# Raw-Bass two-layer GAT plus MoE-FFN kernel: second-layer weight fold, overflow-loop guards and cross-engine ordering in the fused FFN phase

A Trainium2 kernel in raw Bass, reviewed for correctness before it was run.

## The reference

~~~python
import numpy as np
import jax
import jax.numpy as jnp
def _softmax(x, axis=-1):
    return jax.nn.softmax(x, axis=axis)
def _gelu(x):
    return jax.nn.gelu(x, approximate=True)
def _silu(x):
    return jax.nn.silu(x)
def _sigmoid(x):
    return jax.nn.sigmoid(x)
def _layernorm(x, axis=-1, eps=1e-05):
    m = jnp.mean(x, axis=axis, keepdims=True)
    v = jnp.var(x, axis=axis, keepdims=True)
    return (x - m) / jnp.sqrt(v + eps)
def _scatter_add(tgt, idx, src, axis=0):
    return tgt.at[idx].add(src)
def _segment_sum(src, seg, n):
    return jax.ops.segment_sum(src, seg, n)
kernel_name = 'mk_gnn_ffn_d1_gnn_r32_015cac'
def setup_inputs(seed: int=0):
    np.random.seed(seed)
    _w = jnp.asarray
    def _rec_inputs():
        import jax
        import jax.numpy as jnp
        _gk = jax.random.key(seed)
        x = -8.776e-05 + 1 * jax.random.normal(jax.random.fold_in(_gk, 1), (10000, 512), jnp.float32)
        src = jax.random.randint(jax.random.fold_in(_gk, 2), (10000,), 0, 10000, jnp.int32)
        dst = jax.random.randint(jax.random.fold_in(_gk, 3), (10000,), 0, 10000, jnp.int32)
        _o = jnp.argsort(dst, stable=True)
        src = src[_o]
        dst = dst[_o]
        return (x, src, dst)
    x, src, dst = _rec_inputs()
    def _L0_gnn_setup():
        import jax, jax.numpy as jnp
        import numpy as np
        N = 10000
        E = 5000
        H = 4
        C = 256
        D_IN = 512
        D_OUT = 512
        NEG_SLOPE = 0.2
        def gat_conv(x, src, dst, W, a_src, a_dst, bias):
            n = x.shape[0]
            h = (x @ W).reshape(n, H, C)
            al_s = jnp.einsum('nhc,hc->nh', h, a_src)
            al_d = jnp.einsum('nhc,hc->nh', h, a_dst)
            e = jax.nn.leaky_relu(al_s[src] + al_d[dst], NEG_SLOPE)
            emax = jax.ops.segment_max(e, dst, num_segments=n)
            w = jnp.exp(e - emax[dst])
            denom = jax.ops.segment_sum(w, dst, num_segments=n)
            alpha = w / denom[dst]
            out = jax.ops.segment_sum(h[src] * alpha[:, :, None], dst, num_segments=n)
            return out.reshape(n, H * C) + bias
        key = jax.random.key(seed)
        ks = jax.random.split(key, 13)
        s = 0.05
        return {'x': jax.random.normal(ks[0], (N, D_IN), jnp.float32), 'edge_index': jax.random.randint(ks[1], (2, E), 0, N, dtype=jnp.int32), 'W1': jax.random.normal(ks[2], (D_IN, H * C), jnp.float32) * s, 'a_src1': jax.random.normal(ks[3], (H, C), jnp.float32) * s, 'a_dst1': jax.random.normal(ks[4], (H, C), jnp.float32) * s, 'b1': jnp.zeros((H * C,), jnp.float32), 'W2': jax.random.normal(ks[5], (H * C, H * C), jnp.float32) * s, 'a_src2': jax.random.normal(ks[6], (H, C), jnp.float32) * s, 'a_dst2': jax.random.normal(ks[7], (H, C), jnp.float32) * s, 'b2': jnp.zeros((H * C,), jnp.float32), 'Wfc': jax.random.normal(ks[8], (H * C, D_OUT), jnp.float32) * s, 'bfc': jnp.zeros((D_OUT,), jnp.float32)}
    _L0_gnn_all = _L0_gnn_setup()
    _L0_gnn_in = {k: v for k, v in _L0_gnn_all.items() if k in ('W1', 'a_src1', 'a_dst1', 'b1', 'W2', 'a_src2', 'a_dst2', 'b2', 'Wfc', 'bfc')}
    del _L0_gnn_all
    def _L0_ffn_setup():
        import jax, jax.numpy as jnp
        import numpy as np
        K = 2
        key = jax.random.key(seed)
        ks = jax.random.split(key, 6)
        B, T, d, E, dff = (2, 64, 512, 8, 64)
        x = jax.random.normal(ks[0], (B, T, d), dtype=jnp.float32)
        Wg = jax.random.normal(ks[1], (d, E), dtype=jnp.float32) * 0.02
        W1 = jax.random.normal(ks[2], (E, d, dff), dtype=jnp.float32) * 0.02
        b1 = jnp.zeros((E, dff), dtype=jnp.float32)
        W2 = jax.random.normal(ks[3], (E, dff, d), dtype=jnp.float32) * 0.02
        b2 = jnp.zeros((E, d), dtype=jnp.float32)
        return {'x': x, 'Wg': Wg, 'W1': W1, 'b1': b1, 'W2': W2, 'b2': b2}
    _L0_ffn_all = _L0_ffn_setup()
    _L0_ffn_in = {k: v for k, v in _L0_ffn_all.items() if k in ('Wg', 'W1', 'b1', 'W2', 'b2')}
    del _L0_ffn_all
    return {'x': x, 'src': src, 'dst': dst, 'L0_gnn_W1': _L0_gnn_in['W1'], 'L0_gnn_a_src1': _L0_gnn_in['a_src1'], 'L0_gnn_a_dst1': _L0_gnn_in['a_dst1'], 'L0_gnn_b1': _L0_gnn_in['b1'], 'L0_gnn_W2': _L0_gnn_in['W2'], 'L0_gnn_a_src2': _L0_gnn_in['a_src2'], 'L0_gnn_a_dst2': _L0_gnn_in['a_dst2'], 'L0_gnn_b2': _L0_gnn_in['b2'], 'L0_gnn_Wfc': _L0_gnn_in['Wfc'], 'L0_gnn_bfc': _L0_gnn_in['bfc'], 'L0_ffn_Wg': _L0_ffn_in['Wg'], 'L0_ffn_W1': _L0_ffn_in['W1'], 'L0_ffn_b1': _L0_ffn_in['b1'], 'L0_ffn_W2': _L0_ffn_in['W2'], 'L0_ffn_b2': _L0_ffn_in['b2']}
def reference(x, src, dst, L0_gnn_W1, L0_gnn_a_src1, L0_gnn_a_dst1, L0_gnn_b1, L0_gnn_W2, L0_gnn_a_src2, L0_gnn_a_dst2, L0_gnn_b2, L0_gnn_Wfc, L0_gnn_bfc, L0_ffn_Wg, L0_ffn_W1, L0_ffn_b1, L0_ffn_W2, L0_ffn_b2):
    import jax
    import jax.numpy as jnp
    def _L0_gnn_ref(x, edge_index, W1, a_src1, a_dst1, b1, W2, a_src2, a_dst2, b2, Wfc, bfc):
        import jax, jax.numpy as jnp
        import numpy as np
        N = 10000
        E = 5000
        H = 4
        C = 256
        D_IN = 512
        D_OUT = 512
        NEG_SLOPE = 0.2
        def gat_conv(x, src, dst, W, a_src, a_dst, bias):
            n = x.shape[0]
            h = (x @ W).reshape(n, H, C)
            al_s = jnp.einsum('nhc,hc->nh', h, a_src)
            al_d = jnp.einsum('nhc,hc->nh', h, a_dst)
            e = jax.nn.leaky_relu(al_s[src] + al_d[dst], NEG_SLOPE)
            emax = jax.ops.segment_max(e, dst, num_segments=n)
            w = jnp.exp(e - emax[dst])
            denom = jax.ops.segment_sum(w, dst, num_segments=n)
            alpha = w / denom[dst]
            out = jax.ops.segment_sum(h[src] * alpha[:, :, None], dst, num_segments=n)
            return out.reshape(n, H * C) + bias
        loop = jnp.arange(N, dtype=edge_index.dtype)
        src = jnp.concatenate([edge_index[0], loop])
        dst = jnp.concatenate([edge_index[1], loop])
        h = jax.nn.relu(gat_conv(x, src, dst, W1, a_src1, a_dst1, b1))
        h = jax.nn.relu(gat_conv(h, src, dst, W2, a_src2, a_dst2, b2))
        return h @ Wfc + bfc
    def _L0_ffn_ref(x, Wg, W1, b1, W2, b2):
        import jax, jax.numpy as jnp
        import numpy as np
        K = 2
        logits = jnp.einsum('btd,de->bte', x, Wg)
        probs = jax.nn.softmax(logits, axis=-1)
        top_p, _top_i = jax.lax.top_k(probs, K)
        top_p = top_p / jnp.sum(top_p, axis=-1, keepdims=True)
        b2_sum = jnp.sum(b2, axis=0)
        out = jnp.zeros_like(x)
        for i in range(K):
            w_in = x * top_p[..., i:i + 1]
            h = jax.nn.gelu(jnp.einsum('btd,edf->ebtf', w_in, W1) + b1[:, None, None, :], approximate=False)
            out = out + jnp.einsum('ebtf,efd->btd', h, W2) + b2_sum
        return out
    edge_index = jnp.stack([src, dst])
    x = x + _L0_gnn_ref(_layernorm(x, axis=-1), edge_index, L0_gnn_W1, L0_gnn_a_src1, L0_gnn_a_dst1, L0_gnn_b1, L0_gnn_W2, L0_gnn_a_src2, L0_gnn_a_dst2, L0_gnn_b2, L0_gnn_Wfc, L0_gnn_bfc)
    x = x + _L0_ffn_ref(_layernorm(x, axis=-1)[None], L0_ffn_Wg, L0_ffn_W1, L0_ffn_b1, L0_ffn_W2, L0_ffn_b2)[0]
    return x
_drawn_inputs = setup_inputs
def setup_inputs(seed=0):
    import zlib
    import numpy as np
    out = dict(_drawn_inputs(seed))
    spreads = {'L0_gnn_b1': (0.0, 0.1),
     'L0_gnn_b2': (0.0, 0.1),
     'L0_gnn_bfc': (0.0, 0.1),
     'L0_ffn_b1': (0.0, 0.267),
     'L0_ffn_b2': (0.0, 0.1)}
    factors = {'L0_gnn_a_dst2': 2.943, 'L0_ffn_Wg': 8.0}
    for name, (base, spread) in spreads.items():
        noise = np.random.default_rng([zlib.crc32(name.encode()), seed]).standard_normal(out[name].shape)
        drawn = base * np.exp(spread * noise) if base else spread * noise
        out[name] = jnp.asarray(drawn.astype(out[name].dtype))
    for name, factor in factors.items():
        out[name] = (out[name] * factor).astype(out[name].dtype)
    return out
~~~

## The kernel before

This version deadlocked:

~~~text
DeadlockException: Deadlock detected!
simulate(): machine quiescent with 5 timeline(s) still parked — deadlock:
  core 0 I-1444: parked on SemWait { wait: SyncWait { sync_type: semaphore, id: 106, ant_name: Some("fold2"), wait_mode: sem_ge_imm, wait_value: Some(64), wait_reg: None }, receive_overhead_ns: 12 }
  core 0 I-149: parked on SemWait { wait: SyncWait { sync_type: semaphore, id: 139, ant_name: Some("cleared"), wait_mode: sem_ge_imm, wait_value: Some(1), wait_reg: None }, receive_overhead_ns: 0 }
  core 0 I-3788: parked on SemWait { wait: SyncWait { sync_type: semaphore, id: 135, ant_name: Some("gathered00"), wait_mode: sem_ge_imm, wait_value: Some(16), wait_reg: None }, receive_overhead_ns: 11 }
  core 0 I-386: parked on SemWait { wait: SyncWait { sync_type: semaphore, id: 106, ant_name: Some("fold2"), wait_mode: sem_ge_imm, wait_value: Some(64), wait_reg: None }, receive_overhead_ns: 8 }
  core 0 I-6805: parked on SemWait { wait: SyncWait { sync_type: semaphore, id: 139, ant_name: Some("cleared"), wait_mode: sem_ge_imm, wait_value: Some(1), wait_reg: None }, receive_overhead_ns: 4 }
  The program has branches, so an instruction said to be still to come may never run.
  Core 0: PE is stuck at I-1444 (TensorLoad, kernel.py:494): fold2 (Sem106) is 0 and must be >= 64. Nothing found on this core adds to it.
  Core 0: PL is stuck at I-386 (EventSemaphore, just before kernel.py:334): fold2 (Sem106) is 0 and must be >= 64. Nothing found on this core adds to it.
[cut]
~~~

Parts that the change does not touch are left out, as marked.

~~~python
from contextlib import ExitStack
from types import SimpleNamespace
import concourse.bass as bass
from concourse import mybir
F32 = mybir.dt.float32
BF16 = mybir.dt.bfloat16
I32 = mybir.dt.int32
U32 = mybir.dt.uint32
ALU = mybir.AluOpType
ACT = mybir.ActivationFunctionType
AX = mybir.AxisListType
ds = bass.ds
P = 128
EPS = 1e-5
SLOPE = 0.2
BIG = 1e30
NODES = 125
HEADS = 4
OVMUL = 16384
def first(tile_half, u):
    return SimpleNamespace(t=tile_half * 2 + u, h=tile_half, u=u)
def after(s):
# ... lines 23 to 27 left out
def is_zero(t):
    return isinstance(t, int) and t == 0
def wait(eng, sem, value):
    if not isinstance(value, int) or value > 0:
        eng.wait_ge(sem, value)
def gnn_ffn_kernel(nc, x, src, dst, w1, as1, ad1, b1, w2, as2, ad2, b2, wfc, bfc, wg, f1, fb1, f2, fb2, out):
    N, D = x.shape
    E = src.shape[0]
    HC = w1.shape[1]
    C = HC // HEADS
    EX, _, DFF = f1.shape
    FF = EX * DFF
    TILES = N // NODES
    HALF = TILES // 2
    EC = E // NODES
    KD, KH, KF = D // P, HC // P, FF // P
    ROW = HC + 2 * HEADS
    MAIN = 2 * TILES
    SLOTS = MAIN + (E // P + 2)
    ROWS = TILES * P
    DUMMY = 1 << 20
    WC_LOADS = 16 * (EX + 6)
    assert N % NODES == 0 and E % NODES == 0 and TILES % 2 == 0 and SLOTS % 2 == 0
    table1 = nc.dram_tensor("table1", (ROWS, ROW), F32, kind="Internal").ap()
    table2 = nc.dram_tensor("table2", (ROWS, ROW), F32, kind="Internal").ap()
    slots_dram = nc.dram_tensor("slots", (P * SLOTS, 2), I32, kind="Internal").ap()
    ctx = ExitStack()
    with ctx:
        def sb(name, shape, dt=F32, to=ctx):
            return to.enter_context(nc.sbuf_tensor(name, shape, dt))
        def sem(name):
            return ctx.enter_context(nc.semaphore(name))
        bank = [ctx.enter_context(nc.psum_tensor(f"bank{i}", [P, 512], F32)) for i in range(8)]
# ... lines 61 to 111 left out
        G = [sb(f"G{u}", [P, 2, ROW]) for u in range(2)]
        H = [sb(f"H{u}", [P, ROW]) for u in range(2)]
        GO = sb("GO", [P, ROW])
        gidx = [sb(f"gidx{u}", [P, 2], I32) for u in range(2)]
        goidx = sb("goidx", [P, 1], I32)
        OH = sb("OH", [P, 2, P])
        NM = sb("NM", [P, 2, P])
        AM = sb("AM", [P, 2, HEADS, P])
# ... lines 120 to 124 left out
        S = sb("S", [P, 2, HEADS, P])
# ... lines 126 to 169 left out
        (index_staged, onehot, nomatch, masked, maskedT, onehotT, onehotT_copied, edge_max, node_max, lgt_sum,
         shift_ready, self_logit, self_weight, edge_rhs, edge_logit, edge_weight, scatter_ready, aggregated, den_done,
         den_total, den_inv, self_scale, self_scaled, mix_done, mixedT, relu_done) = (sem(n) for n in (
             "index_staged", "onehot", "nomatch", "masked", "maskedT", "onehotT", "onehotT_copied", "edge_max",
             "node_max", "lgt_sum", "shift_ready", "self_logit", "self_weight", "edge_rhs", "edge_logit",
             "edge_weight", "scatter_ready", "aggregated", "den_done", "den_total", "den_inv", "self_scale",
             "self_scaled", "mix_done", "mixedT", "relu_done"))
        (ov_staged, ov_in, ov1_masked, ov1_dve, ov1_T, ov1_max, ov2_onehot, ov2_T, ov2_copied, ov2_rhs, ov2_logit,
         ov2_weight, ov2_scatter, ov2_agg, ov2_den) = (sem(n) for n in (
             "ov_staged", "ov_in", "ov1_masked", "ov1_dve", "ov1_T", "ov1_max", "ov2_onehot", "ov2_T", "ov2_copied",
             "ov2_rhs", "ov2_logit", "ov2_weight", "ov2_scatter", "ov2_agg", "ov2_den"))
        dense_done, h2_lo, h2_hi = sem("dense_done"), sem("h2_lo"), sem("h2_hi")
        stored2 = [sem(f"stored2_{u}") for u in range(2)]
        xc_in = [sem(f"xc_in{u}") for u in range(2)]
        out_stored = [sem(f"out_stored{u}") for u in range(2)]
        (fc_done, c_x2, c_stats, c_xn, c_xT, c_xTc, gate_done, f1_done, c_top, c_exp, c_prob, ffn_in, gelu_done,
         gsum_done, c_gT, gT_copied, f2_done, out_sum) = (sem(n) for n in (
             "fc_done", "c_x2", "c_stats", "c_xn", "c_xT", "c_xTc", "gate_done", "f1_done", "c_top", "c_exp",
             "c_prob", "ffn_in", "gelu_done", "gsum_done", "c_gT", "gT_copied", "f2_done", "out_sum"))
        def phase_tile(s, phase):
            return SimpleNamespace(t=s.t, h=s.h, u=s.u, T=s.t + TILES * phase, TH=s.h + HALF * phase, phase=phase)
        def early(eng, value):
            return value if isinstance(value, int) else eng.snap(eng.to_reg(value))
        def alone(eng, sem, value):
            eng.wait_ge(consts, 1)
            eng.wait_ge(sem, value)
        def overflow(eng, s, total):
            a = eng.value_load(ov_start[0:1, ds(s.t, 1)], min_val=0, max_val=SLOTS - MAIN)
            b = eng.value_load(ov_start[0:1, ds(s.t + 1, 1)], min_val=0, max_val=SLOTS - MAIN)
            return a, b, (total if s.phase else 0)
        def over_tiles(eng, body):
            body(first(0, 0), True)
            body(first(0, 1), True)
            with eng.Fori(1, HALF - 1) as it:
                body(first(it, 0), True)
                body(first(it, 1), True)
            body(first(HALF - 1, 0), True)
            body(first(HALF - 1, 1), False)
        with nc.Block() as block:
            @block.sync
            def _(sp):
                sp.dma_start(dst_i[0:NODES, :], dst.rearrange("(p c) -> p c", c=EC)).then_inc(edges_in, 16)
                sp.dma_start(src_i[0:NODES, :], src.rearrange("(p c) -> p c", c=EC)).then_inc(edges_in, 16)
# ... lines 213 to 216 left out
                for i, a in enumerate((as1, ad1, as2, ad2)):
                    sp.dma_start(a_bc[:, i, :], a.rearrange("h c -> (h c)").partition_broadcast(P)).then_inc(w1_in, 16)
                sp.dma_start(w2_sb[:, :, :], w2.rearrange("(k p) n -> p k n", p=P)).then_inc(w2_in, 16)
                for to, of in ((b1_bc, b1), (b2_bc, b2)):
                    sp.dma_start(to[:, :], of.partition_broadcast(P)).then_inc(w2_in, 16)
                sp.dma_start(wfc_sb[:, :, :], wfc.rearrange("(k p) n -> p k n", p=P)).then_inc(wc_in, 16)
                for e in range(EX):
# ... lines 224 to 291 left out
            def _(pool):
# ... lines 293 to 315 left out
                with pool.Fori(0, EC // 4) as it:
# ... lines 317 to 322 left out
                    for i in range(4):
                        pool.indirect_dma_start(
                            out=slots_dram, out_offset=bass.IndirectOffsetOnAxis(ap=idx_st[0:NODES, i:i + 1], axis=0),
                            in_=pair_st[0:NODES, i, :], in_offset=None).then_inc(scattered[i], 16)
                for i in range(4):
                    pool.wait_ge(scattered[i], 16 * (EC // 4))
                pool.wait_ge(fold2, KH * 8)
                pool.wait_ge(h1_done, TILES)
                for u in range(2):
# ... lines 332 to 340 left out
                def gather(s, table):
                    counted = early(pool, s.T + 1)
                    pool.tensor_copy(gidx[s.u][:, :], slot_meta[:, ds(2 * s.t, 2), 0]).then_inc(index_staged, 1)
                    alone(pool, index_staged, counted)
                    for c in range(2):
                        pool.indirect_dma_start(
                            out=G[s.u][:, c, :], out_offset=None, in_=table,
                            in_offset=bass.IndirectOffsetOnAxis(ap=gidx[s.u][:, c:c + 1], axis=0),
                            bounds_check=ROWS - 1, oob_is_err=False).then_inc(gathered[s.u][c], 16)
                def gather_overflow(s, table):
                    a, b, off = overflow(pool, s, total)
                    def one(g, nth):
                        counted = early(pool, nth + 1)
                        pool.tensor_copy(goidx[:, :], slot_meta[:, ds(g + MAIN, 1), 0]).then_inc(ov_staged, 1)
                        alone(pool, ov_staged, counted)
                        pool.indirect_dma_start(
                            out=GO[:, :], out_offset=None, in_=table,
                            in_offset=bass.IndirectOffsetOnAxis(ap=goidx[:, 0:1], axis=0),
                            bounds_check=ROWS - 1, oob_is_err=False).then_inc(ov_in, 16)
                    with pool.Fori(a, b) as g:
                        alone(pool, ov2_agg, a + off)
                        pool.wait_ge(ov1_masked, g + off)
                        one(g, a + g + off * 2)
                    with pool.Fori(a, b) as g:
                        alone(pool, ov1_masked, b + off)
                        pool.wait_ge(ov2_agg, g + off)
                        one(g, b + g + off * 2)
                for phase, table, stored in ((0, table1, stored1), (1, table2, stored2)):
                    for u in range(2):
                        pool.wait_ge(stored[u], 16 * HALF)
                    if phase:
                        pool.wait_ge(aggregated, TILES)
                    for u in range(2):
                        gather(phase_tile(first(0, u), phase), table)
                    def body(s, more):
                        s = phase_tile(s, phase)
                        gather_overflow(s, table)
                        if more:
                            pool.wait_ge(aggregated, s.T + 1)
                            gather(phase_tile(SimpleNamespace(t=s.t + 2, h=s.h + 1, u=s.u), phase), table)
                    with pool.Fori(0, HALF - 1) as it:
                        body(first(it, 0), True)
                        body(first(it, 1), True)
# ... lines 384 to 386 left out
            def _(pe):
# ... lines 388 to 390 left out
                pe.matmul(bank[7][:, 128:128 + TILES], ones[0:NODES, :], count_pt[0:NODES, :],
                          start=True, stop=True).then_inc(pl_base, 1)
                pe.wait_ge(fold1, KD * 8)
                pe.wait_ge(w1_in, 16 * 5)
                def turn(s):
# ... lines 396 to 400 left out
                def product(s):
                    pe.wait_ge(xTa_copied, s.t + 1)
                    wait(pe, h1_lo, s.t - 1)
                    wait(pe, h1_hi, 2 * s.t - 2)
                    for k in range(KD):
                        lhs = xTa[s.u][:, k, :]
                        for half in range(2):
                            pe.matmul(bank[2 + 2 * s.u + half][:, :], lhs, w1_sb[:, k, half * 512:(half + 1) * 512],
                                      start=(k == 0), stop=(k == KD - 1))
                        ins = pe.matmul(bank[6 + s.u][:, 256:264], lhs, v1_sb[:, k, :], start=(k == 0),
                                        stop=(k == KD - 1))
                    ins.then_inc(h1_done, 1)
                pe.wait_ge(placed, 1)
# ... lines 414 to 418 left out
                over_tiles(pe, a_body)
                def turn_masked(s):
                    pe.wait_ge(masked, s.T + 1)
                    wait(pe, relu_done, 2 * s.T)
                    for c in range(2):
                        for h in range(HEADS):
                            ins = pe.transpose(bank[c][:, h * P:(h + 1) * P], AM[:, c, h, :], ident[:, :])
                    ins.then_inc(maskedT, 1)
                    for c in range(2):
                        ins = pe.transpose(ohT_ps[:, c, :], OH[:, c, :], ident[:, :])
                    ins.then_inc(onehotT, 1)
                    a, b, off = overflow(pe, s, total)
                    with pe.Fori(a, b) as g:
                        pe.wait_ge(ov1_masked, g + off + 1)
                        for h in range(HEADS):
                            ins = pe.transpose(bank[0][:, h * P:(h + 1) * P], AMo[:, h, :], ident[:, :])
                        ins.then_inc(ov1_T, 1)
                def target_values(s):
                    pe.wait_ge(shift_ready, 2 * s.T + 2)
                    pe.wait_ge(onehotT_copied, s.T + 1)
                    for c in range(2):
                        ins = pe.matmul(edge_ps[:, c, :], ohT[:, c, :], rhs8, start=True, stop=True)
                    ins.then_inc(edge_rhs, 1)
                def aggregate(s):
                    pe.wait_ge(scatter_ready, s.T + 1)
                    for c in range(2):
                        for h in range(HEADS):
                            ins = pe.matmul(bank[3 + h // 2][:, (h % 2) * C:(h % 2 + 1) * C], S[:, c, h, :],
                                            G[s.u][:, c, h * C:(h + 1) * C], start=(c == 0 and h % 2 == 0),
                                            stop=True, skip_group_check=True)
                    ins.then_inc(aggregated, 1)
                    for c in range(2):
                        ins = pe.matmul(den_ps, OH[:, c, :], w[:, c, :], start=(c == 0), stop=(c == 1))
                    ins.then_inc(den_done, 1)
                    a, b, off = overflow(pe, s, total)
                    with pe.Fori(a, b) as g:
                        pe.wait_ge(ov2_onehot, g + off + 1)
                        pe.transpose(ohT_o_ps, OHo[:, :], ident[:, :]).then_inc(ov2_T, 1)
                        pe.wait_ge(ov2_copied, g + off + 1)
                        pe.matmul(edge_o_ps, ohTo[:, :], rhs8, start=True, stop=True).then_inc(ov2_rhs, 1)
                        pe.wait_ge(ov2_scatter, g + off + 1)
                        for h in range(HEADS):
                            pe.matmul(bank[3 + h // 2][:, (h % 2) * C:(h % 2 + 1) * C], So[:, h, :],
                                      GO[:, h * C:(h + 1) * C], start=False, stop=True, skip_group_check=True)
                        pe.matmul(den_o_ps, OHo[:, :], wo, start=True, stop=True).then_inc(ov2_agg, 1)
                def turn_mixed(s):
                    for half in range(2):
                        pe.wait_ge(mix_done, 4 * s.T + 2 + 2 * half)
# ... lines 467 to 470 left out
                def dense(s, ks):
# ... lines 472 to 475 left out
                    for k in ks:
                        for half in range(2):
                            pe.matmul(bank[5 + half][:, :], hT[:, k, :], w2_sb[:, k, half * 512:(half + 1) * 512],
                                      start=(k == 0), stop=(k == KH - 1), skip_group_check=True)
                        ins = pe.matmul(bank[7][:, 0:8], hT[:, k, :], v2_sb[:, k, :], start=(k == 0),
                                        stop=(k == KH - 1), skip_group_check=True)
                    if ks[-1] == KH - 1:
# ... lines 483 to 490 left out
                pe.wait_ge(ov_ready, 1)
                pe.wait_ge(w2_in, 16 * 3)
                pe.wait_ge(fold2, KH * 8)
                total = pe.snap(pe.value_load(ov_start[0:1, TILES:TILES + 1], min_val=0, max_val=SLOTS - MAIN))
                prepare(phase_tile(first(0, 0), 0))
# ... lines 496 to 521 left out
                def c_body(s, more):
# ... lines 523 to 527 left out
                    wait(pe, gT_copied, s.t)
                    for k in range(KH):
                        ins = pe.matmul(bank[5][:, :], hT[:, k, :], wfc_sb[:, k, :], start=(k == 0), stop=(k == KH - 1))
                    ins.then_inc(fc_done, 1)
                    if more:
                        target_values(n)
                    if not is_zero(s.t):
                        ffn_out(before(s))
                    pe.wait_ge(c_xn, s.t + 1)
                    for k in range(KD):
                        ins = pe.transpose(bank[5][:, k * P:(k + 1) * P], xn2[:, k * P:(k + 1) * P], ident[:, :])
                    ins.then_inc(c_xT, 1)
                    pe.wait_ge(c_xTc, s.t + 1)
                    for k in range(KD):
                        ins = pe.matmul(gate_ps, xT2[:, k, :], wg_sb[:, k, :], start=(k == 0), stop=(k == KD - 1))
                    ins.then_inc(gate_done, 1)
                    for k in range(KD):
                        ins = pe.matmul(bank[6][:, :], xT2[:, k, :], f1_sb[:, k, :], start=(k == 0), stop=(k == KD - 1))
                    ins.then_inc(f1_done, 1)
                    if more:
                        aggregate(n)
                    pe.wait_ge(gsum_done, s.t + 1)
                    for k in range(KF):
                        ins = pe.transpose(bank[5][:, k * P:(k + 1) * P], gsum[:, k * P:(k + 1) * P], ident[:, :])
                    ins.then_inc(c_gT, 1)
                    if more:
                        turn_mixed(n)
                over_tiles(pe, c_body)
                ffn_out(first(HALF - 1, 1))
            @block.vector
            def _(v):
                pl = SimpleNamespace(n=0)
                def step(ins):
# ... lines 561 to 571 left out
                def split(node, tile, rest, tmp_i):
                    step(v.tensor_scalar(tmp_i, node, 1.0 / NODES, None, ALU.mult))
                    settle()
                    step(v.tensor_copy(tile, tmp_i))
# ... lines 576 to 578 left out
                    step(v.tensor_scalar(e(9), rest, 0.0, None, ALU.is_lt))
                    step(v.tensor_scalar(e(8), rest, float(NODES), None, ALU.is_ge))
                    settle()
                    step(v.tensor_tensor(tile, tile, e(9), ALU.subtract))
                    settle()
                    step(v.tensor_tensor(tile, tile, e(8), ALU.add))
                    settle()
                    step(v.scalar_tensor_tensor(rest, tile, -float(NODES), node, ALU.mult, ALU.add))
                    settle()
                split(e(0), e(2), e(3), ei[0:n_, 0, :])
                split(e(1), e(4), e(5), ei[0:n_, 1, :])
                step(v.scalar_tensor_tensor(pairs[0:n_, :, 0], e(4), float(P), e(5), ALU.mult, ALU.add))
                step(v.tensor_copy(pairs[0:n_, :, 1], e(3)))
                full = [n_, EC, TILES]
                step(v.tensor_tensor(onehot_t[0:n_, :, :], e(2).unsqueeze(2).to_broadcast(full),
                                     iota_tile[0:n_, :].unsqueeze(1).to_broadcast(full), ALU.is_equal))
                settle()
                v.tensor_reduce(count_pt[0:n_, :], onehot_t[0:n_, :, :].rearrange("p c t -> p t c"), AX.X,
                                ALU.add).then_inc(count_done, 1)
                full = [n_, EC, EC]
                step(v.tensor_tensor(same[0:n_, :, :], e(2).unsqueeze(2).to_broadcast(full),
                                     e(2).unsqueeze(1).to_broadcast(full), ALU.is_equal))
                settle()
                step(v.tensor_tensor(same[0:n_, :, :], same[0:n_, :, :], earlier[0:n_, :, :], ALU.mult))
                settle()
                step(v.tensor_reduce(e(6), same[0:n_, :, :], AX.X, ALU.add))
                v.wait_ge(pl_base, 1)
                step(v.tensor_scalar(base_t[:, 0, :], bank[7][:, 128:128 + TILES], -float(P + 1), None, ALU.add))
                settle()
                step(v.tensor_copy(ov_i[:, 0, :], base_t[:, 0, :]))
                settle()
                step(v.tensor_scalar(ov_i[:, 1, :], ov_i[:, 0, :], 7, None, ALU.arith_shift_right))
                settle()
                step(v.tensor_scalar(base_t[:, 1, :], ov_i[:, 1, :], 0.0, None, ALU.max))
                settle()
                step(v.tensor_copy(scan[:, 0, :], base_t[:, 1, :]))
                settle()
                cur, d = 0, 1
                while d < TILES:
                    step(v.tensor_copy(scan[:, 1 - cur, 0:d], scan[:, cur, 0:d]))
                    step(v.tensor_tensor(scan[:, 1 - cur, d:TILES], scan[:, cur, d:TILES],
                                         scan[:, cur, 0:TILES - d], ALU.add))
                    settle()
                    cur, d = 1 - cur, 2 * d
                step(v.memset(ov_start[0:1, :], 0))
                settle()
                v.tensor_copy(ov_start[0:1, 1:TILES + 1], scan[0:1, cur, :]).then_inc(ov_ready, 1)
                step(v.tensor_tensor(base_t[:, 2, :], scan[:, cur, :], base_t[:, 1, :], ALU.subtract))
                for to, what in ((7, bank[7][0:n_, 0:TILES]), (8, base_t[0:n_, 2, :])):
                    settle()
                    full = [n_, EC, TILES]
                    step(v.tensor_copy(base_t[0:n_, 0, :], what))
                    settle()
                    hi_i, lo_f, hi_f = ov_i[0:n_, 0, :], base_t[0:n_, 0, :], base_t[0:n_, 1, :]
                    step(v.tensor_copy(hi_i, lo_f))
                    settle()
                    step(v.tensor_scalar(ov_i[0:n_, 1, :], hi_i, 7, None, ALU.arith_shift_right))
                    settle()
                    step(v.tensor_copy(hi_f, ov_i[0:n_, 1, :]))
                    settle()
                    step(v.scalar_tensor_tensor(lo_f, hi_f, -128.0, lo_f, ALU.mult, ALU.add))
# ... lines 640 to 658 left out
                step(v.scalar_tensor_tensor(e(7), e(2), -2.0, e(8), ALU.mult, ALU.add))
                step(v.tensor_scalar(e(5), e(0), 2.0, None, ALU.is_ge))
                step(v.scalar_tensor_tensor(e(4), e(2), 2.0, e(0), ALU.mult, ALU.add))
                settle()
                step(v.tensor_scalar(e(7), e(7), float(MAIN - 2), None, ALU.add))
                settle()
                step(v.tensor_tensor(e(7), e(7), e(5), ALU.mult))
                settle()
                step(v.tensor_tensor(e(4), e(4), e(7), ALU.add))
                settle()
                v.scalar_tensor_tensor(slot_idx[0:n_, :], e(1), float(SLOTS), e(4), ALU.mult,
                                       ALU.add).then_inc(placed, 1)
                v.wait_ge(placed, 1)
                v.tensor_copy(e(0), e(1)).then_inc(placed, 1)
                def fold(w_sb, k_all, v_sb, which, done):
                    for k in range(k_all):
                        for j in range(2):
                            for h in range(HEADS):
                                i = (k * 2 + j) * HEADS + h
                                wait(v, done, i)
                                v.tensor_tensor_reduce(
                                    fold_out[:, :], w_sb[:, k, h * C:(h + 1) * C],
                                    a_bc[:, which + j, h * C:(h + 1) * C], 1.0, 0.0, ALU.mult, ALU.add,
                                    v_sb[:, k, j * HEADS + h:j * HEADS + h + 1]).then_inc(done, 1)
                v.wait_ge(w1_in, 16 * 5)
                fold(w1_sb, KD, v1_sb, 0, fold1)
                def inverse_root(stat, sem_, n):
                    a, y, t = stat[:, 7:8], stat[:, 8:9], stat[:, 9:10]
                    ops = [lambda: v.tensor_scalar(a, a, EPS, None, ALU.add),
                           lambda: v.tensor_scalar(t.bitcast(I32), a.bitcast(I32), 1, None, ALU.arith_shift_right),
                           lambda: v.tensor_scalar(y.bitcast(I32), t.bitcast(I32), -1.0, float(0x5f3759df),
                                                   ALU.mult, ALU.add)]
                    ops += [lambda: v.scalar_tensor_tensor(t, y, a, y, ALU.mult, ALU.mult),
                            lambda: v.tensor_scalar(t, t, -0.5, 1.5, ALU.mult, ALU.add),
                            lambda: v.tensor_tensor(y, y, t, ALU.mult)] * 3
                    for i, op in enumerate(ops):
                        op().then_inc(sem_, 1)
                        v.wait_ge(sem_, n + i + 1)
                def normalise(xt, xn, stat, sem_, n, done):
                    counted = early(v, n + 1)
                    v.bn_stats(stat[:, 0:6], xt).then_inc(sem_, 1)
                    alone(v, sem_, counted)
                    v.bn_aggr(stat[:, 6:8], stat[:, 0:6]).then_inc(sem_, 1)
                    v.wait_ge(sem_, n + 2)
# ... lines 703 to 741 left out
                                    ALU.add).then_inc(masked, 1)
                def maximum(s):
                    a, b, off = overflow(v, s, total)
                    v.wait_ge(maskedT, s.T + 1)
                    for c in range(2):
                        v.tensor_reduce(mx2[:, c, :],
                                        bank[c][:, :].rearrange("p (h e) -> p h e", h=HEADS), AX.X,
                                        ALU.max).then_inc(edge_max, 1)
                    v.wait_ge(edge_max, 3 * s.T + 2)
                    counted = early(v, 3 * s.T + 3)
                    v.tensor_tensor(mx, mx2[:, 0, :], mx2[:, 1, :], ALU.max).then_inc(edge_max, 1)
                    alone(v, edge_max, counted)
                    with v.Fori(a, b) as g:
                        v.wait_ge(ov_in, (a + g + off * 2 + 1) * 16)
                        mask_overflow(g, off, 1)
                        v.wait_ge(ov1_T, g + off + 1)
                        v.tensor_reduce(mxo, bank[0][:, :].rearrange("p (h e) -> p h e", h=HEADS), AX.X,
                                        ALU.max).then_inc(ov1_max, 1)
                        v.wait_ge(ov1_max, (g + off) * 2 + 1)
                        v.tensor_tensor(mx, mx, mxo, ALU.max).then_inc(ov1_max, 1)
                        v.wait_ge(ov1_max, (g + off) * 2 + 2)
                    v.wait_ge(self_in[s.u], 16 * s.TH + 16)
                    als, ald = al_src(H[s.u]), al_dst(H[s.u])
                    v.tensor_tensor(mx, mx, als, ALU.max).then_inc(node_max, 1)
                    v.wait_ge(node_max, s.T + 1)
                    v.tensor_tensor(lsum, mx, ald, ALU.add).then_inc(lgt_sum, 1)
                    v.wait_ge(lgt_sum, s.T + 1)
                    v.tensor_copy(rhs8[:, 0:4], ald).then_inc(shift_ready, 1)
                    v.scalar_tensor_tensor(rhs8[:, 4:8], lsum, SLOPE, lsum, ALU.mult, ALU.max).then_inc(shift_ready, 1)
                    v.tensor_tensor(selfz, als, ald, ALU.add).then_inc(self_logit, 1)
                    v.wait_ge(self_logit, 3 * s.T + 1)
                    v.scalar_tensor_tensor(selfz, selfz, SLOPE, selfz, ALU.mult, ALU.max).then_inc(self_logit, 1)
                    v.wait_ge(self_logit, 3 * s.T + 2)
                    v.wait_ge(shift_ready, 2 * s.T + 2)
# ... lines 776 to 788 left out
                def logits(zt, als, per_target, sem_, n):
                    v.tensor_tensor(zt, als, per_target[0], ALU.add).then_inc(sem_, 1)
                    v.wait_ge(sem_, n + 1)
                    v.scalar_tensor_tensor(zt, zt, SLOPE, zt, ALU.mult, ALU.max).then_inc(sem_, 1)
                    v.wait_ge(sem_, n + 2)
                    v.tensor_tensor(zt, zt, per_target[1], ALU.subtract).then_inc(sem_, 1)
                    v.wait_ge(sem_, n + 3)
                    v.tensor_scalar(zt, zt, 0.0, None, ALU.min).then_inc(sem_, 1)
                def scatter(s):
                    v.wait_ge(edge_rhs, s.T + 1)
                    logits(z, G[s.u][:, :, HC:HC + HEADS], (edge_ps[:, :, 0:4], edge_ps[:, :, 4:8]), edge_logit, 4 * s.T)
                    v.wait_ge(edge_weight, s.T + 1)
                    full = [P, 2, HEADS, P]
                    v.tensor_tensor(S[:, :, :, :], OH[:, :, :].unsqueeze(2).to_broadcast(full),
                                    w.unsqueeze(3).to_broadcast(full), ALU.mult).then_inc(scatter_ready, 1)
                def mix(s, bias):
                    a, b, off = overflow(v, s, total)
                    v.wait_ge(den_done, s.T + 1)
                    v.wait_ge(self_weight, s.T + 1)
                    counted = early(v, s.T + 1)
                    v.tensor_tensor(dsum, den_ps, wself, ALU.add).then_inc(den_total, 1)
                    alone(v, den_total, counted)
                    with v.Fori(a, b) as g:
                        v.wait_ge(ov_in, (b + g + off * 2 + 1) * 16)
                        mask_overflow(g, off, 2)
                        v.wait_ge(ov2_T, g + off + 1)
                        v.tensor_copy(ohTo[:, :], ohT_o_ps).then_inc(ov2_copied, 1)
                        v.wait_ge(ov2_rhs, g + off + 1)
                        logits(zo, al_src(GO), (edge_o_ps[:, 0:4], edge_o_ps[:, 4:8]), ov2_logit, (g + off) * 4)
                        v.wait_ge(ov2_weight, g + off + 1)
                        full = [P, HEADS, P]
                        v.tensor_tensor(So[:, :, :], OHo[:, :].unsqueeze(1).to_broadcast(full),
                                        wo.unsqueeze(2).to_broadcast(full), ALU.mult).then_inc(ov2_scatter, 1)
                        v.wait_ge(ov2_agg, g + off + 1)
                        v.tensor_tensor(dsum, dsum, den_o_ps, ALU.add).then_inc(ov2_den, 1)
# ... lines 824 to 858 left out
                v.wait_ge(fb2_sum, 1)
                v.tensor_scalar(fb2_twice[:, :], bank[7][:, :], 2.0, None, ALU.mult).then_inc(c_const, 1)
                v.wait_ge(c_const, 1)
                prepare(phase_tile(first(0, 0), 1), b2_bc)
# ... lines 863 to 869 left out
                def c_body(s, more):
# ... lines 871 to 884 left out
                    alone(v, gate_done, s.t + 1)
                    v.max(m8, gate_ps).then_inc(c_top, 1)
                    v.wait_ge(c_top, 2 * s.t + 1)
                    v.tensor_scalar(nmax, m8[:, 0:1], -1.0, None, ALU.mult).then_inc(c_top, 1)
                    v.wait_ge(c_exp, s.t + 1)
                    v.reciprocal(rsum, esum).then_inc(c_prob, 1)
                    v.wait_ge(c_prob, 5 * s.t + 1)
                    v.tensor_scalar(e8, e8, rsum, None, ALU.mult).then_inc(c_prob, 1)
                    v.wait_ge(c_prob, 5 * s.t + 2)
                    v.tensor_tensor(s2, e8[:, 0:1], e8[:, 1:2], ALU.add).then_inc(c_prob, 1)
                    v.wait_ge(c_prob, 5 * s.t + 3)
                    v.reciprocal(s2, s2).then_inc(c_prob, 1)
                    v.wait_ge(c_prob, 5 * s.t + 4)
                    v.tensor_scalar(p2, e8[:, 0:2], s2, None, ALU.mult).then_inc(c_prob, 1)
                    v.wait_ge(c_prob, 5 * s.t + 5)
                    v.wait_ge(f1_done, s.t + 1)
# ... lines 901 to 912 left out
            def _(act):
# ... lines 914 to 925 left out
                act.wait_ge(ov_ready, 1)
                act.wait_ge(cleared, 1)
                total = act.snap(act.value_load(ov_start[0:1, TILES:TILES + 1], min_val=0, max_val=SLOTS - MAIN))
                def spread(s):
                    act.wait_ge(onehotT, s.T + 1)
                    act.copy(ohT[:, :, :].rearrange("p c e -> p (c e)"), small[:, 0:256]).then_inc(onehotT_copied, 1)
                    act.wait_ge(self_logit, 3 * s.T + 3)
                    act.activation(wself, selfz, ACT.Exp).then_inc(self_weight, 1)
                def weigh(s):
                    act.wait_ge(edge_logit, 4 * s.T + 4)
                    act.activation(w, z, ACT.Exp).then_inc(edge_weight, 1)
                    a, b, off = overflow(act, s, total)
                    with act.Fori(a, b) as g:
                        act.wait_ge(ov2_logit, (g + off) * 4 + 4)
                        act.activation(wo, zo, ACT.Exp).then_inc(ov2_weight, 1)
                def relu(s):
                    for half in range(2):
                        act.wait_ge(mixedT, 2 * s.T + 1 + half)
                        act.activation(hT[:, 4 * half:4 * half + 4, :].rearrange("p k n -> p (k n)"),
                                       bank[half][:, :], ACT.Relu).then_inc(relu_done, 1)
                def prepare(s):
                    spread(s)
                    weigh(s)
                    relu(s)
                prepare(phase_tile(first(0, 0), 0))
# ... lines 951 to 962 left out
                def c_body(s, more):
# ... lines 964 to 968 left out
                    if more:
                        weigh(n)
                    act.wait_ge(c_top, 2 * s.t + 2)
                    act.activation(e8, m8, ACT.Exp, bias=nmax, accum_out=esum).then_inc(c_exp, 1)
                    act.wait_ge(ffn_in, 2 * s.t + 2)
# ... lines 974 to 980 left out
_INS = ['x', 'src', 'dst', 'L0_gnn_W1', 'L0_gnn_a_src1', 'L0_gnn_a_dst1', 'L0_gnn_b1', 'L0_gnn_W2', 'L0_gnn_a_src2',
        'L0_gnn_a_dst2', 'L0_gnn_b2', 'L0_gnn_Wfc', 'L0_gnn_bfc', 'L0_ffn_Wg', 'L0_ffn_W1', 'L0_ffn_b1', 'L0_ffn_W2',
        'L0_ffn_b2']
def kernel(**inputs):
# ... lines 985 to 989 left out
    for name in _INS:
        a = np.ascontiguousarray(inputs[name])
        arrays[f"in_{name}"] = a
        args.append(nc.dram_tensor(f"in_{name}", a.shape, mybir.dt.from_np(a.dtype), kind="ExternalInput").ap())
    args.append(nc.dram_tensor("out", arrays["in_x"].shape, F32, kind="ExternalOutput").ap())
# ... lines 995 to 998 left out
~~~

## The change

The kernel runs two graph-attention layers and a top-2 FFN over 80 tiles of 125 nodes, with hand-written semaphores across five engines. This revision computes the second layer's folded attention vectors (`fold2`) on the Vector engine right after the first, so that PE and Pool can proceed. It wraps each per-tile overflow loop in `each`, so an empty range is skipped, and it clamps the overflow count before the shift. It also adds PE waits in `c_body` so that the gate, edge and denominator products can share one PSUM bank with their readers.

~~~diff
--- before.py
+++ after.py
@@ -1,5 +1,5 @@
-from contextlib import ExitStack
+from contextlib import ExitStack, contextmanager
 from types import SimpleNamespace
 import concourse.bass as bass
 from concourse import mybir
 F32 = mybir.dt.float32
@@ -196,8 +196,13 @@
         def overflow(eng, s, total):
             a = eng.value_load(ov_start[0:1, ds(s.t, 1)], min_val=0, max_val=SLOTS - MAIN)
             b = eng.value_load(ov_start[0:1, ds(s.t + 1, 1)], min_val=0, max_val=SLOTS - MAIN)
             return a, b, (total if s.phase else 0)
+        @contextmanager
+        def each(eng, a, b):
+            with eng.If(a < b):
+                with eng.Fori(a, b) as g:
+                    yield g
         def over_tiles(eng, body):
             body(first(0, 0), True)
             body(first(0, 1), True)
             with eng.Fori(1, HALF - 1) as it:
@@ -349,20 +354,21 @@
                             bounds_check=ROWS - 1, oob_is_err=False).then_inc(gathered[s.u][c], 16)
                 def gather_overflow(s, table):
                     a, b, off = overflow(pool, s, total)
                     def one(g, nth):
+                        pool.wait_ge(ov_in, nth * 16)
                         counted = early(pool, nth + 1)
                         pool.tensor_copy(goidx[:, :], slot_meta[:, ds(g + MAIN, 1), 0]).then_inc(ov_staged, 1)
                         alone(pool, ov_staged, counted)
                         pool.indirect_dma_start(
                             out=GO[:, :], out_offset=None, in_=table,
                             in_offset=bass.IndirectOffsetOnAxis(ap=goidx[:, 0:1], axis=0),
                             bounds_check=ROWS - 1, oob_is_err=False).then_inc(ov_in, 16)
-                    with pool.Fori(a, b) as g:
+                    with each(pool, a, b) as g:
                         alone(pool, ov2_agg, a + off)
                         pool.wait_ge(ov1_masked, g + off)
                         one(g, a + g + off * 2)
-                    with pool.Fori(a, b) as g:
+                    with each(pool, a, b) as g:
                         alone(pool, ov1_masked, b + off)
                         pool.wait_ge(ov2_agg, g + off)
                         one(g, b + g + off * 2)
                 for phase, table, stored in ((0, table1, stored1), (1, table2, stored2)):
@@ -427,9 +433,9 @@
                     for c in range(2):
                         ins = pe.transpose(ohT_ps[:, c, :], OH[:, c, :], ident[:, :])
                     ins.then_inc(onehotT, 1)
                     a, b, off = overflow(pe, s, total)
-                    with pe.Fori(a, b) as g:
+                    with each(pe, a, b) as g:
                         pe.wait_ge(ov1_masked, g + off + 1)
                         for h in range(HEADS):
                             ins = pe.transpose(bank[0][:, h * P:(h + 1) * P], AMo[:, h, :], ident[:, :])
                         ins.then_inc(ov1_T, 1)
@@ -450,9 +456,9 @@
                     for c in range(2):
                         ins = pe.matmul(den_ps, OH[:, c, :], w[:, c, :], start=(c == 0), stop=(c == 1))
                     ins.then_inc(den_done, 1)
                     a, b, off = overflow(pe, s, total)
-                    with pe.Fori(a, b) as g:
+                    with each(pe, a, b) as g:
                         pe.wait_ge(ov2_onehot, g + off + 1)
                         pe.transpose(ohT_o_ps, OHo[:, :], ident[:, :]).then_inc(ov2_T, 1)
                         pe.wait_ge(ov2_copied, g + off + 1)
                         pe.matmul(edge_o_ps, ohTo[:, :], rhs8, start=True, stop=True).then_inc(ov2_rhs, 1)
@@ -536,16 +542,19 @@
                     pe.wait_ge(c_xn, s.t + 1)
                     for k in range(KD):
                         ins = pe.transpose(bank[5][:, k * P:(k + 1) * P], xn2[:, k * P:(k + 1) * P], ident[:, :])
                     ins.then_inc(c_xT, 1)
+                    if more:
+                        pe.wait_ge(edge_logit, 4 * n.T + 3)
                     pe.wait_ge(c_xTc, s.t + 1)
                     for k in range(KD):
                         ins = pe.matmul(gate_ps, xT2[:, k, :], wg_sb[:, k, :], start=(k == 0), stop=(k == KD - 1))
                     ins.then_inc(gate_done, 1)
                     for k in range(KD):
                         ins = pe.matmul(bank[6][:, :], xT2[:, k, :], f1_sb[:, k, :], start=(k == 0), stop=(k == KD - 1))
                     ins.then_inc(f1_done, 1)
                     if more:
+                        pe.wait_ge(c_top, 2 * s.t + 1)
                         aggregate(n)
                     pe.wait_ge(gsum_done, s.t + 1)
                     for k in range(KF):
                         ins = pe.transpose(bank[5][:, k * P:(k + 1) * P], gsum[:, k * P:(k + 1) * P], ident[:, :])
@@ -602,15 +611,15 @@
                 step(v.tensor_tensor(same[0:n_, :, :], same[0:n_, :, :], earlier[0:n_, :, :], ALU.mult))
                 settle()
                 step(v.tensor_reduce(e(6), same[0:n_, :, :], AX.X, ALU.add))
                 v.wait_ge(pl_base, 1)
-                step(v.tensor_scalar(base_t[:, 0, :], bank[7][:, 128:128 + TILES], -float(P + 1), None, ALU.add))
+                step(v.tensor_scalar(base_t[:, 0, :], bank[7][:, 128:128 + TILES], -float(P + 1), 0.0, ALU.add, ALU.max))
                 settle()
                 step(v.tensor_copy(ov_i[:, 0, :], base_t[:, 0, :]))
                 settle()
                 step(v.tensor_scalar(ov_i[:, 1, :], ov_i[:, 0, :], 7, None, ALU.arith_shift_right))
                 settle()
-                step(v.tensor_scalar(base_t[:, 1, :], ov_i[:, 1, :], 0.0, None, ALU.max))
+                step(v.tensor_copy(base_t[:, 1, :], ov_i[:, 1, :]))
                 settle()
                 step(v.tensor_copy(scan[:, 0, :], base_t[:, 1, :]))
                 settle()
                 cur, d = 0, 1
@@ -681,8 +690,11 @@
                                     a_bc[:, which + j, h * C:(h + 1) * C], 1.0, 0.0, ALU.mult, ALU.add,
                                     v_sb[:, k, j * HEADS + h:j * HEADS + h + 1]).then_inc(done, 1)
                 v.wait_ge(w1_in, 16 * 5)
                 fold(w1_sb, KD, v1_sb, 0, fold1)
+                v.wait_ge(w2_in, 16 * 3)
+                v.wait_ge(fold1, KD * 8)
+                fold(w2_sb, KH, v2_sb, 2, fold2)
                 def inverse_root(stat, sem_, n):
                     a, y, t = stat[:, 7:8], stat[:, 8:9], stat[:, 9:10]
                     ops = [lambda: v.tensor_scalar(a, a, EPS, None, ALU.add),
                            lambda: v.tensor_scalar(t.bitcast(I32), a.bitcast(I32), 1, None, ALU.arith_shift_right),
@@ -750,9 +762,9 @@
                     v.wait_ge(edge_max, 3 * s.T + 2)
                     counted = early(v, 3 * s.T + 3)
                     v.tensor_tensor(mx, mx2[:, 0, :], mx2[:, 1, :], ALU.max).then_inc(edge_max, 1)
                     alone(v, edge_max, counted)
-                    with v.Fori(a, b) as g:
+                    with each(v, a, b) as g:
                         v.wait_ge(ov_in, (a + g + off * 2 + 1) * 16)
                         mask_overflow(g, off, 1)
                         v.wait_ge(ov1_T, g + off + 1)
                         v.tensor_reduce(mxo, bank[0][:, :].rearrange("p (h e) -> p h e", h=HEADS), AX.X,
@@ -802,14 +814,14 @@
                     v.tensor_tensor(S[:, :, :, :], OH[:, :, :].unsqueeze(2).to_broadcast(full),
                                     w.unsqueeze(3).to_broadcast(full), ALU.mult).then_inc(scatter_ready, 1)
                 def mix(s, bias):
                     a, b, off = overflow(v, s, total)
+                    counted = early(v, s.T + 1)
                     v.wait_ge(den_done, s.T + 1)
                     v.wait_ge(self_weight, s.T + 1)
-                    counted = early(v, s.T + 1)
                     v.tensor_tensor(dsum, den_ps, wself, ALU.add).then_inc(den_total, 1)
                     alone(v, den_total, counted)
-                    with v.Fori(a, b) as g:
+                    with each(v, a, b) as g:
                         v.wait_ge(ov_in, (b + g + off * 2 + 1) * 16)
                         mask_overflow(g, off, 2)
                         v.wait_ge(ov2_T, g + off + 1)
                         v.tensor_copy(ohTo[:, :], ohT_o_ps).then_inc(ov2_copied, 1)
@@ -934,9 +946,9 @@
                 def weigh(s):
                     act.wait_ge(edge_logit, 4 * s.T + 4)
                     act.activation(w, z, ACT.Exp).then_inc(edge_weight, 1)
                     a, b, off = overflow(act, s, total)
-                    with act.Fori(a, b) as g:
+                    with each(act, a, b) as g:
                         act.wait_ge(ov2_logit, (g + off) * 4 + 4)
                         act.activation(wo, zo, ACT.Exp).then_inc(ov2_weight, 1)
                 def relu(s):
                     for half in range(2):
~~~

## The check

The check is the build for the chip, then a run in the instruction-level simulator with its race detector on. The run must end, and the outputs must be finite and agree with the reference within bounds. The ways it can end:

A. it passes
B. a data race: two accesses to the same memory (SBUF, PSUM or DRAM) that nothing orders, a PSUM bank conflict among them
C. a semaphore race: a wait that different increments can meet, or an increment or clear that is not ordered with a wait and can change what the wait sees
D. deadlock or hang: instructions wait on each other for ever, whether the build finds the cycle, the simulator stops, or the run times out
E. NaN or inf turns up in an output or on the way
F. wrong values: finite, but they differ from the reference by more than the check allows
G. a read of memory that was never written or still holds another tile's data, or an access out of bounds
H. the build refuses the kernel: no space, an operand or instruction that the hardware rules do not allow, or a check of the builder such as low-precision accumulation
I. the chip stops the program with an error

## The review, before the run

**`fold2` (the old deadlock).**
- `fold(w2_sb, KH, v2_sb, 2, fold2)` adds one per (k, j, h), which is 8·2·4 = 64. PE and Pool wait for `KH * 8` = 64.
- Its inputs are covered. `w2_in` gets 3×16 from w2, b1 and b2, and the wait is `16 * 3`. `a_bc` is covered by `w1_in` at 80.
- `fold_out` is shared with fold1. `v.wait_ge(fold1, KD * 8)` is 32, exactly fold1's total, so the reuse is ordered.
- The w2 load depends on nothing visible that DVE produces later, so moving the fold ahead of phase A adds no visible cycle.

**Overflow loops.**
- With 10000 random edges a tile holds about 125 edges (sigma about 11), and two main slots hold 256.
- `count - 129`, clamped at 0 and shifted by 7, is therefore 0 for every tile. Every `ov_start` is 0 and every range is empty.
- All five engines go through `each`, so none of `ov_in`, `ov1_*` and `ov2_*` moves, and `off` = `total` = 0.
- The clamp before the shift gives the same numbers as the old clamp after it.
- `pool.wait_ge(ov_in, nth * 16)` correctly serialises `GO` gathers but never runs here.
- The remaining risk is the builder's handling of `eng.If(a < b)` around a dynamic `Fori`.

**The small PSUM bank in `c_body`.** The new waits imply that `ohT_ps`, `edge_ps`, `den_ps` and `gate_ps` share a bank. The Trainium skill's PSUM page makes any two engines on one bank and quadrant a collision, even at disjoint columns. The order for tile s with next tile n is:
- The `ohT_ps` transpose is read by ACT. `target_values` waits `onehotT_copied`, so this pair is ordered.
- `edge_ps` is read by DVE in the first and third operations of `logits`. PE now waits `edge_logit, 4 * n.T + 3` before the gate matmul, which is exactly the third.
- `gate_ps` is read only by `v.max`. PE waits `c_top, 2 * s.t + 1` before `aggregate(n)` writes `den_ps`.
- `den_ps` is read in `mix`. `turn_mixed` waits `mix_done`, a later DVE result, before PE reaches the next `turn_masked`.

**Could those waits form a cycle?**
- DVE must run `scatter(n)` before `alone(v, gate_done, ...)`. ACT already runs `weigh(n)` before `c_top`, so the design needs that order anyway.
- What DVE needs to get that far (`fc_done`, `edge_rhs`, `c_xT`) is issued by PE before the new wait.
- The DVE lines just before the gate are not shown, so this is inferred.

**Other buffers.**
- `G[u]`: the refill waits `aggregated, s.T + 1`, after the last matmul that reads G.
- `gidx[u]` is rewritten only behind a wait on `aggregated` too.
- `S`, `OH` and `w` are rewritten only after `den_done` of the previous tile, directly or through DVE order.
- `hT`: `relu(n)` follows `mixedT`, which PE issues after the dense or fc reads.
- Banks 0 and 1: `wait(pe, relu_done, 2 * s.T)` precedes the transposes.
- Banks 3 and 4: `scatter_ready` of the next tile follows `mix`.
- Bank 5: `c_xn`, `c_xTc`, `gsum_done` and `gT_copied` form a chain.
- In `mix`, moving `early` ahead of the waits keeps both waits before the `den_ps` read.

**PSUM flags.** `start=(c == 0 and h % 2 == 0)` clears the bank once. The odd head then overwrites and c = 1 accumulates, which agrees with the skill's first_mm rule.

**Numerics.**
- The shift is leaky_relu(max + ald), which is monotone, so exponents are at most 0. The `min 0` protects dummy rows.
- `wself` and the edge weights share that shift, so the denominator is positive.
- Dummy gather rows keep old G contents, zeroed at first if the hidden clear covers G, and `OH` multiplies them by zero.
- Top-2 and the doubled `b2` sum match the reference.

**Least trusted place.** The fused `c_body` deserves the least trust. Its bank sharing crosses three engines, this path had never run before, and part of its DVE and ACT code is hidden. The memory reused at `cleared` comes next. Every visible pair is ordered.

Chances: A 0.47, B 0.19, C 0.06, D 0.12, E 0.03, F 0.06, G 0.02, H 0.04, I 0.01.

Forecast: A

## The result

The version passed the check.

## Why

**`fold2`.** The earlier run decides this place. PE stood at the first `fold2` wait after `over_tiles(pe, a_body)`, and Pool stood at its own `pool.wait_ge(fold2, KH * 8)`. The tool says of `fold2` that "Nothing found on this core adds to it". The other three parked timelines waited on `cleared` and `gathered00`. Pool reaches its first `gather` only after its `fold2` wait. Its missing clear fits the two `cleared` waits, although the line that raises `cleared` is left out.

The new `fold(w2_sb, KH, v2_sb, 2, fold2)` adds 8·2·4 = 64, which is the waited value. Its operands are ordered by `v.wait_ge(w2_in, 16 * 3)` and the earlier `w1_in` wait. `v.wait_ge(fold1, KD * 8)` orders the reuse of `fold_out`. Placing the fold behind the first gathered tile on DVE would have kept the circle: DVE would wait for a gather that Pool issues only after `fold2` (not run).

**Edge logits and gate.** The added waits and the PE order fit one small bank holding `ohT_ps`, `edge_ps`, `den_ps` and `gate_ps`. Their definitions are left out, so this is inferred.
- `logits` raises `edge_logit` four times per tile, and its third operation is the last to read `edge_ps`.
- Take s.t = 0 and n as the next tile of phase 1, so n.T = 81. Tiles 0 to 80 give 324, and the third operation of tile 81 gives 327 = 4·81 + 3.
- `pe.wait_ge(edge_logit, 4 * n.T + 3)` therefore holds the gate matmul until DVE is done with `edge_ps`. A value of `+ 1` would let the gate matmul overlap the subtract (not run).

**Gate and denominator.** `c_top` rises twice per tile, and the first increment is on `v.max(m8, gate_ps)`. `pe.wait_ge(c_top, 2 * s.t + 1)` before `aggregate(n)` thus keeps the `den_ps` matmuls behind the only visible read of `gate_ps`. In PE order the four gate matmuls run together, and so do the two `den_ps` matmuls. Neither `start` clears the bank's bits in the middle of the other's sum.

**No new cycle.** In PE code order, `target_values(n)` and the `c_xT` transposes come before the new `edge_logit` wait. They raise `edge_rhs`, which DVE needs for `logits`, and `c_xT`. ACT has `weigh(n)` before its `c_top` wait. The DVE lines between are left out, so the passing run closes this point.

**Overflow loops.** About 125 edges fall on each tile, and a tile needs 257 for an extra slot. The ranges are therefore empty for data like this, and `each` skips the bodies alike on Pool, PE, DVE and ACT, the engines that use it. The passing run shows that the build accepts the guarded loop.

**What stays open.** The old run stopped before the new waits in `c_body` could matter, and no run leaves out a single part. It is not shown which waits were necessary, nor what an unguarded `Fori(a, b)` does when a equals b. The bodies of the overflow loops, with the new `pool.wait_ge(ov_in, nth * 16)`, have most likely never executed.

## On a chip

By the Trainium skill's PSUM page, two engines on one bank and quadrant at once raise `PSUM_COLLISION` on the chip, and the small bank that PE, ACT and DVE appear to share depends on the kernel's own waits and program order to avoid it. By the code, a graph with more than 256 edges on one tile would enter overflow loops that this input leaves empty. No chip run is shown.

## The review in hindsight

The review was right. The step that decided it was counting the waits against their increments: 64 for `fold2`, the third operation of `logits` for `4 * n.T + 3`, and `v.max` for `2 * s.t + 1`. It then checked that PE issues what DVE needs ahead of the new waits.

It also put numbers on the overflow ranges. That showed that the long overflow protocol could not affect this check, and left the builder's handling of the guard as the risk the review named there. It marked the step that rests on hidden DVE lines as inferred.

Two gaps are real but small. The review says that all five engines go through `each`, but the diff puts it on four: Pool, PE, DVE and ACT. Bank 6, written by the `f1` matmuls, is missing from the list of banks, and bank 7 is not named either, so "Every visible pair is ordered" was wider than the work shown. For bank 6 in `c_body` a visible line supports it: `pe.wait_ge(gsum_done, s.t + 1)` stands before the next trip's `f1` write. The `gsum` of a tile depends on the GELU of its `f1` result, though the reading lines are left out.

## What to carry to other kernels

When a tool says that nothing adds to a semaphore, look for the missing producer, count its increments against every waiter, and place it ahead of any wait that depends on those waiters. When several small results share a PSUM bank, find the last read of each and check that the writer of the next waits on that operation's increment, or on a later one that implies it. A pass covers only the branches that the input enters, so work out from the data which loops are empty.
